# A change to a kernel

A Trainium2 kernel in Tile for eight cores. Each change is traced through the code before it is run; then its result is given, and at the end why.

## The inputs

From the reference program:

~~~python
kernel_name = 'mk_adaln_d1_jaxref_r4_4acef3'
_drawn_inputs = setup_float32
def setup_float32(seed: int=0):
    np.random.seed(seed)
    _w = jnp.asarray
    def _L0_attn_setup():
        import jax, jax.numpy as jnp
        import numpy as np
        import math
        D_MODEL = 512
        NUM_HEADS = 16
        HEAD_DIM = D_MODEL // NUM_HEADS
        key = jax.random.key(0)
        k_x, k_wqkv, k_bqkv, k_wo, k_bo = jax.random.split(key, 5)
        B, S = (2, 512)
        scale = 1.0 / math.sqrt(D_MODEL)
        return {'x': jax.random.normal(k_x, (B, S, D_MODEL), dtype=jnp.float32), 'w_qkv': jax.random.normal(k_wqkv, (3 * D_MODEL, D_MODEL), dtype=jnp.float32) * scale, 'b_qkv': jax.random.normal(k_bqkv, (3 * D_MODEL,), dtype=jnp.float32) * 0.01, 'w_out': jax.random.normal(k_wo, (D_MODEL, D_MODEL), dtype=jnp.float32) * scale, 'b_out': jax.random.normal(k_bo, (D_MODEL,), dtype=jnp.float32) * 0.01}
    _L0_attn_in = _L0_attn_setup()
    def _L0_ffn_setup():
        import jax, jax.numpy as jnp
        import numpy as np
        H = 512
        F = 352
        E = 64
        TOP_K = 6
        CAP = 128
        SCALE = 1.0
        F_SH = 2 * F
        B, S = (1, 512)
        key = jax.random.key(0)
        ks = jax.random.split(key, 8)
        s = 0.02
        return {'hidden_states': jax.random.normal(ks[0], (B, S, H), jnp.float32), 'gate_w': jax.random.normal(ks[1], (E, H), jnp.float32) * s, 'w_gate': jax.random.normal(ks[2], (E, H, F), jnp.float32) * s, 'w_up': jax.random.normal(ks[3], (E, H, F), jnp.float32) * s, 'w_down': jax.random.normal(ks[4], (E, F, H), jnp.float32) * s, 'sh_gate': jax.random.normal(ks[5], (F_SH, H), jnp.float32) * s, 'sh_up': jax.random.normal(ks[6], (F_SH, H), jnp.float32) * s, 'sh_down': jax.random.normal(ks[7], (H, F_SH), jnp.float32) * s}
    _L0_ffn_in = _L0_ffn_setup()
    _L0_c = _w((lambda *s: np.random.randn(*s).astype(np.float32) * 0.05)(2, 512))
    _L0_wmod = _w((lambda *s: np.random.randn(*s).astype(np.float32) * 0.05)(512, 6 * 512) * 512 ** (-0.5))
    _d = {'L0_attn_x': _L0_attn_in['x'], 'L0_attn_w_qkv': _L0_attn_in['w_qkv'], 'L0_attn_b_qkv': _L0_attn_in['b_qkv'], 'L0_attn_w_out': _L0_attn_in['w_out'], 'L0_attn_b_out': _L0_attn_in['b_out'], 'L0_ffn_gate_w': _L0_ffn_in['gate_w'], 'L0_ffn_w_gate': _L0_ffn_in['w_gate'], 'L0_ffn_w_up': _L0_ffn_in['w_up'], 'L0_ffn_w_down': _L0_ffn_in['w_down'], 'L0_ffn_sh_gate': _L0_ffn_in['sh_gate'], 'L0_ffn_sh_up': _L0_ffn_in['sh_up'], 'L0_ffn_sh_down': _L0_ffn_in['sh_down'], 'L0_c': _L0_c, 'L0_wmod': _L0_wmod}
    _x0 = _d['L0_attn_x']
    _d['L0_attn_x'] = jax.random.normal(jax.random.fold_in(jax.random.key(0), 1), (2, 1024, 512), dtype=_x0.dtype)
    del _x0
    return _d
def setup_float32(seed=0):
    import zlib
    import numpy as np
    out = dict(_drawn_inputs(seed))
    spreads = {}
    factors = {'L0_attn_b_qkv': 8.0,
     'L0_attn_b_out': 8.0,
     'L0_ffn_gate_w': 8.0,
     'L0_ffn_w_gate': 8.0,
     'L0_ffn_w_up': 8.0,
     'L0_ffn_w_down': 8.0,
     'L0_ffn_sh_gate': 4.014,
     'L0_ffn_sh_up': 3.924,
     'L0_ffn_sh_down': 3.919}
    for name, (base, spread) in spreads.items():
        noise = np.random.default_rng([zlib.crc32(name.encode()), seed]).standard_normal(out[name].shape)
        drawn = base * np.exp(spread * noise) if base else spread * noise
        out[name] = jnp.asarray(drawn.astype(out[name].dtype))
    for name, factor in factors.items():
        out[name] = (out[name] * factor).astype(out[name].dtype)
    return out
def setup_inputs():
    return {k: jnp.asarray(v).astype(jnp.bfloat16) for k, v in setup_float32(0).items()}
~~~

## The kernel

This version passes the check below. Parts that the changes do not touch are left out, as marked.

~~~python
import contextlib
from concourse import mybir, bass
from concourse.kernels.custom_comms import mesh
G = [list(range(8))]
C8 = ("core_a", "core_b", "hbm")
BF = mybir.dt.bfloat16
F32 = mybir.dt.float32
I32 = mybir.dt.int32
A = mybir.AluOpType
F = mybir.ActivationFunctionType
AX = mybir.AxisListType
def input_shard_spec():
# ... lines 13 to 19 left out
def kernel(tc, ins, outs):
# ... lines 21 to 29 left out
    scale = 32.0 ** -0.5
    V, S, P, T, D = nc.vector, nc.scalar, nc.gpsimd, nc.tensor, nc.sync
# ... lines 32 to 36 left out
    with tc.sbuf_pool(name="k", bufs=1) as k:
        kept = k
# ... lines 39 to 46 left out
        wm5 = kept.tile([128, 4, 1536], BF, name="wm5", tag="wm5")
        wm = early.tile([128, 4, 1536], BF, name="wm")
        wmr = wmod.rearrange("(k p) n -> p k n", p=128)
        def load_wm(m, n=1):
            D.dma_start(out=wm[:, :, m * 512:(m + n) * 512], in_=wmr[:, :, m * 512:(m + n) * 512])
# ... lines 52 to 74 left out
        for m in range(3):
            D.dma_start(out=wm5[:, :, m * 512:(m + 1) * 512], in_=wmr[:, :, (3 + m) * 512:(4 + m) * 512])
        sgn = kept.tile([128, 6, 512], BF, name="sgn", tag="sgn")
        sun = kept.tile([128, 6, 512], BF, name="sun", tag="sun")
        sdn = kept.tile([128, 4, 704], BF, name="sdn")
        for (dst, src) in ((sgn, sg), (sun, su)):
            D.dma_start(out=dst[:, 0:5, :], in_=src[0:640, :].rearrange("(c p) d -> p c d", p=128))
            D.dma_start(out=dst[0:64, 5, :], in_=src[640:704, :])
        D.dma_start(out=sdn[:], in_=sd.rearrange("(c p) f -> p c f", p=128))
        wex = {}
        def load_experts(pool, e0, e1):
            for e in range(e0, e1):
                tg = pool.tile([128, 4, 384], BF, name=f"wg{e}", tag=f"wg{e}")
                tu = pool.tile([128, 4, 384], BF, name=f"wu{e}", tag=f"wu{e}")
# ... lines 89 to 101 stand in the diff
        P.iota(ior[:], pattern=[[1, 128]], base=0, channel_multiplier=0, allow_small_or_imprecise_dtypes=True)
        ioc = k.tile([128, 1], F32, name="ioc")
        P.iota(ioc[:], pattern=[[0, 1]], base=0, channel_multiplier=1, allow_small_or_imprecise_dtypes=True)
        idn = k.tile([128, 128], BF, name="idn")
        V.tensor_scalar(idn[:], ior[:], ioc[:, 0:1], None, op0=A.is_equal)
        half = k.tile([1, 1], BF, name="half")
        P.memset(half[:], 0.5)
        mhalf = k.tile([128, 8], F32, name="mhalf")
        P.memset(mhalf[:], -0.5)
# ... lines 111 to 113 left out
        V.tensor_scalar(cmask[:], ior[:], ioc[:, 0:1], -1e30, op0=A.is_gt, op1=A.mult)
        ei = k.tile([128, 128], I32, name="ei")
        P.iota(ei[:], pattern=[[0, 16], [1, 8]], base=0, channel_multiplier=0)
        pe = k.tile([128, 1], I32, name="pe")
        P.iota(pe[:], pattern=[[0, 1]], base=0, channel_multiplier=1)
        ones = k.tile([128, 128], BF, name="ones")
        P.memset(ones[:], 1.0)
        vv = early.tile([128, 8, 4, 33], BF, name="vv")
        P.memset(vv[:, :, :, 32:33], 1.0)
# ... lines 123 to 125 left out
        same = k.tile([128, 128], F32, name="same")
        mtx = k.tile([128, 128], BF, name="mtx")
        blk = k.tile([128, 8], BF, name="blk")
        def more_constants():
# ... lines 130 to 134 left out
            V.tensor_scalar(tri[:], ior[:], ioc[:, 0:1], None, op0=A.is_ge)
            V.tensor_scalar(hblk[:], ior[:, 0:4], pef[:, 2:3], None, op0=A.is_equal)
        def last_constants():
            V.tensor_scalar(same[:], ei[:], pef[:, 0:1], None, op0=A.is_equal)
            V.scalar_tensor_tensor(mtx[:], ior[:], ioc[:, 0:1], same[:], op0=A.is_gt, op1=A.mult)
            V.tensor_copy(blk[:], same[:, 0:8])
            V.tensor_tensor(pef[:, 1:2], pef[:, 1:2], pef[:, 3:4], op=A.add)
# ... lines 142 to 150 left out
        gaB = k.tile([128, 512], F32, name="gaB")
        sbB = k.tile([128, 512], F32, name="sbB")
        cbB = k.tile([128, 512], F32, name="cbB")
# ... lines 154 to 160 left out
        with tc.psum_pool(name="p1", bufs=1) as pp:
            def gen(shape, dt):
                return pp.tile(shape, dt, name="gen", tag="gen", bufs=2)
            def sst():
                return pp.tile([128, 2, 512], F32, name="ss", tag="ss", bufs=2)
            wmu = gen([128, 512], F32)
# ... lines 167 to 172 left out
            sT = k.tile([128, 4], BF, name="sT")
            sB = k.tile([128, 4, 128], BF, name="sB")
# ... lines 175 to 177 left out
            def silu_c():
                S.activation(ctn[:], crow[:], F.Tanh, scale=0.5)
                V.scalar_tensor_tensor(srow[:], ctn[:], 1.0, crow[:], op0=A.add, op1=A.mult)
                pst = gen([128, 512], F32)
                for q in range(4):
                    T.matmul(pst[:, q:q + 1], srow[0:1, q * 128:(q + 1) * 128], half[:], start=True, stop=True)
                return pst
            def small():
                return pp.tile([128, 512], F32, name="small", tag="pv", bufs=2)
            def modcol(m):
                psm = small()
                for u in range(4):
                    for q in range(4):
                        T.matmul(psm[:, u:u + 1], (wm if m < 3 else wm5)[:, q, m % 3 * 512 + u * 128:m % 3 * 512 + (u + 1) * 128], sT[:, q:q + 1], start=(q == 0), stop=(q == 3))
                return psm
# ... lines 193 to 201 left out
            def stat_s1(t, n):
                for u in range(t, t + n):
                    S.activation(jks[:], xt[:, u, :], F.Identity, accum_out=nm1[:, u:u + 1])
                P.tensor_scalar(nm1b[:, t:t + n], nm1[:, t:t + n], -(512.0 ** -1.5), None, op0=A.mult)
                P.tensor_scalar(nm1[:, t:t + n], nm1[:, t:t + n], -1.0 / 512, None, op0=A.mult)
            def stat_s2(t, n):
                for u in range(t, t + n):
                    S.activation(jks[:], xt[:, u, :], F.Square, bias=nm1b[:, u:u + 1], scale=512.0 ** -0.5, accum_out=mv1[:, u, 1:2])
            def rstd(t, n, mul=1.0):
                P.tensor_scalar(rs1[:, t:t + n], mv1[:, t:t + n, 1], mul, 1e-5, op0=A.mult, op1=A.add)
                P.tensor_tensor(rs1[:, t:t + n], rs1[:, t:t + n], mhalf[:, t:t + n], op=A.pow)
# ... lines 213 to 215 left out
            def norm_b(t, n, eng):
                P.tensor_tensor(nm1[:, t:t + n], nm1[:, t:t + n], rs1[:, t:t + n], op=A.mult)
                for u in range(t, t + n):
                    if eng is S:
                        S.activation(xt[:, u, :], xt[:, u, :], F.Identity, bias=nm1[:, u:u + 1], scale=rs1[:, u:u + 1])
                    else:
                        V.tensor_scalar(xt[:, u, :], xt[:, u, :], rs1[:, u:u + 1], nm1[:, u:u + 1], op0=A.mult, op1=A.add)
            def trans(hf, qs):
                for q in qs:
                    if q != qs[0]:
                        yield
                    ph = gen([128, 512], BF)
                    for t in range(4):
                        T.transpose(ph[:, t * 128:(t + 1) * 128], xt[:, 4 * hf + t, q * 128:(q + 1) * 128], idn[:])
                    if q % 2 == 0:
                        S.copy(hT[:, q, hf * 512:(hf + 1) * 512], ph[:])
                    else:
                        V.tensor_copy(hT[:, q, hf * 512:(hf + 1) * 512], ph[:])
# ... lines 234 to 236 left out
            def qkv_weights():
                pws_ = []
                for h in range(2):
                    tl = sst()
                    for q2 in range(2):
# ... lines 242 to 244 left out
                        pws_.append(pw)
                for q in range(4):
                    S.copy(wqT[:, q], pws_[q])
            def qkv_bias():
                psb = small()
# ... lines 250 to 252 left out
                V.tensor_tensor(bqf[:], psb[:, 0:2], bq[:], op=A.add)
            pqs = {}
            def qk0(j):
                pqs[j] = gen([128, 512], F32)
                for q in range(4):
                    T.matmul(pqs[j][:], wqS[:, q, j, :], hT[:, q, 0:512], start=(q == 0), stop=(q == 3))
            def qk_out(j):
                dst = (qT, kT)[j][:, 0:512]
                if j == 0:
                    S.activation(dst, pqs[j][:], F.Identity, bias=bqf[:, j:j + 1])
                else:
                    V.tensor_scalar(dst, pqs[j][:], bqf[:, j:j + 1], None, op0=A.add)
            def vproj(hf):
                pv_ = gen([128, 4, 128], F32)
                for t in range(4):
                    for q in range(4):
                        T.matmul(pv_[:, t, :], hT[:, q, (4 * hf + t) * 128:(4 * hf + t + 1) * 128], wqS[:, q, 2, :], start=(q == 0), stop=(q == 3))
                return pv_
            def v_out(hf, pv_):
                V.tensor_tensor(vv[:, 4 * hf:4 * hf + 4, :, 0:32], pv_[:].rearrange("p t (h d) -> p t h d", h=4),
                                bvt[:].rearrange("p (h d) -> p h d", h=4).unsqueeze(1).to_broadcast([128, 4, 4, 32]), op=A.add)
# ... lines 274 to 279 left out
            def bound_sq(hf):
                sl = slice(hf * 512, hf * 512 + 512)
                for j, src in ((0, qT), (1, kT)):
                    P.tensor_tensor(sq[:, j, sl], src[:, sl], src[:, sl], op=A.mult)
            def bound_max(j, hf):
                pb = gen([128, 512], F32)
                T.matmul(pb[0:4, :], hblk[:], sq[:, j, hf * 512:hf * 512 + 512], start=True, stop=True)
                yield
                V.reduce_max(mxs[:, j, hf * 4:hf * 4 + 4], pb[0:4, :].rearrange("p (t n) -> p t n", t=4), axis=AX.X)
            def bound_flag():
                V.tensor_tensor_scan(kpm[:], mxs[:, 1, :], mxs[:, 1, :], 0.0, op0=A.max, op1=A.max)
                V.tensor_tensor(kpm[:], mxs[:, 0, :], kpm[:], op=A.mult)
                V.tensor_scalar(mxs[:, 0, :], kpm[:], 3600.0 * 32.0, None, op0=A.is_le, op1=A.add, accum_out=fl[:])
                V.tensor_copy(flb[:], fl[:])
                yield
                yield
                pb = gen([128, 512], F32)
                T.matmul(pb[0:1, 0:1], flb[:], ones[0:4, 0:1], start=True, stop=True)
                yield
                V.tensor_scalar(fi[:], pb[0:1, 0:1], -1.0, 32.0, op0=A.mult, op1=A.add)
            mtmp = {}
# ... lines 301 to 309 stand in the diff
                else:
                    raw = wk.tile([128, 512], F32, name="mraw", tag="mraw", bufs=1)
                    V.tensor_copy(raw[:], pm[:])
                    mg = wk.tile([128, 512], BF, name="mmg", tag="mmg", bufs=1)
                    yield
                    V.tensor_scalar(mg[:], raw[:], 0.0, 2.0, op0=A.is_ge, op1=A.mult)
                    ng = wk.tile([128, 512], F32, name="mng", tag="mng", bufs=1)
                    V.tensor_scalar(ng[:], raw[:], -1.0, 0.25, op0=A.mult, op1=A.max)
                    yield
                    V.tensor_tensor(ng[:], ng[:], raw[:], op=A.max)
                    V.scalar_tensor_tensor(dst[:], mg[:], -1.0, ng[:], op0=A.add, op1=A.mult)
            gac = k.tile([128, 4], F32, name="gac")
            gam = k.tile([128, 2, 4], F32, name="gam")
            def gacol():
                pc = modcol(2)
                yield
                V.tensor_copy(gac[:], pc[:, 0:4])
# ... lines 327 to 329 left out
                V.scalar_tensor_tensor(gac[:], gam[:, 1, :], -1.0, gam[:, 0, :], op0=A.add, op1=A.mult)
                for e in range(4):
                    P.tensor_scalar(won[:, e, :], won[:, e, :], gac[:, e:e + 1], None, op0=A.mult)
            def wo_t(q):
                pw = gen([128, 512], BF)
                for e in range(4):
                    T.transpose(pw[:, e * 128:(e + 1) * 128], won[:, e, q * 128:(q + 1) * 128], idn[:])
                yield
                if q % 2:
                    V.tensor_copy(woT[:, q, :], pw[:])
                else:
                    S.copy(woT[:, q, :], pw[:])
            def xb_f():
                yield
                bof = early.tile([128, 512], F32, name="bof")
                P.tensor_tensor(bof[:], bob[:], gaB[:], op=A.mult)
                for i in range(2):
                    P.tensor_tensor(xb[:, i, :], xo[:, i, :], bof[:], op=A.add)
            def gw_t():
                pw = gen([128, 4, 64], BF)
                for q in range(4):
                    T.transpose(pw[:, q, :], gwn[:, q * 128:(q + 1) * 128], idn[0:64, 0:64])
                yield
                V.tensor_copy(gwT[:], pw[:])
            gwS = k.tile([128, 2, 4, 64], F32, name="gwS")
            csl = k.tile([128, 2, 64], F32, name="csl")
            cbc = k.tile([128, 4], F32, name="cbc")
# ... lines 357 to 368 stand in the diff
            pvs, ats, active = {}, {}, []
            def scores(cc, pr, j, dum=0):
                off = max(0, 128 * (j - 4 * cc))
                w = 512 - off
                q0 = cc * 512 + off
                ss = sst()
                diag = j >= 4 * cc
                for z in range(dum):
                    T.matmul(ss[:, z % 2, :], zz[:, 0:128], zz[:], start=True, stop=True)
                for hh in range(2):
                    hs = slice(64 * pr + 32 * hh, 64 * pr + 32 * hh + 32)
                    T.matmul(ss[:, hh, 0:w], kT[hs, j * 128:(j + 1) * 128], qT[hs, q0:q0 + w], start=True, stop=True)
                pt = wk.tile([128, 2, 512], BF, name="pt", tag="pt", bufs=5)
                S.activation(pt[:, :, 0:w], ss[:, :, 0:w], F.Exp, scale=scale)
                return pt
# ... lines 384 to 386 left out
            def apply_v(cc, pr, j, pt):
# ... lines 388 to 390 left out
                        ats[cc] = wk.tile([128, 4, 4, 32], BF, name="at", tag="at")
# ... lines 392 to 396 left out
                                 start=(j == 0 and a == 0 and hh == 0), stop=(j == 4 * cc + a), skip_group_check=True)
                if j == 4 * cc + 3:
                    fg = finish(cc, pr, pv)
                    if cc == 0 or pr == 0:
                        active.append(fg)
                    else:
                        next(fg)
                        warm(2)
# ... lines 405 to 415 stand in the diff
                V.reciprocal(rc[:], pv[:, :, :, 32])
                V.tensor_tensor(ats[cc][:, :, 2 * pr:2 * pr + 2, :], pv[:, :, :, 0:32], rc[:].unsqueeze(3).to_broadcast([128, 4, 2, 32]), op=A.mult)
                if pr == 1:
                    yield from to_slots(4 * cc, 4, ats[cc][:].rearrange("p a h d -> p a (h d)"))
            def to_slots(t0, n, at):
                yield
                pa_ = gen([128, 512], BF)
                for a in range(n):
                    T.transpose(pa_[:, a * 128:(a + 1) * 128], at[:, a, :], idn[:])
                yield
# ... lines 426 to 430 left out
            pst = silu_c()
            stat_v(0)
            V.tensor_copy(sT[:], pst[:, 0:4])
# ... lines 434 to 442 left out
            norm_b(3, 1, S)
            warm(2)
            pc = modcol(1)
            V.tensor_scalar(modc[:], pc[:, 0:4], 1.0, None, op0=A.add)
# ... lines 447 to 455 left out
            ps = modcol(0)
# ... lines 457 to 461 left out
            P.tensor_copy(sB[:], sT[:].unsqueeze(2).to_broadcast([128, 4, 128]))
            P.tensor_copy(saB[:], sab[:].unsqueeze(2).to_broadcast([128, 4, 128]))
# ... lines 464 to 471 left out
            pvb = small()
# ... lines 473 to 476 left out
            V.tensor_tensor(bvt[:], pvb[:, 128:256], bvB[:], op=A.add)
            rstd(4, 4)
            P.tensor_tensor(nm1[:, 7:8], nm1[:, 7:8], rs1[:, 7:8], op=A.mult)
            norm(4, 3)
            V.tensor_scalar(xt[:, 7, :], xt[:, 7, :], rs1[:, 7:8], nm1[:, 7:8], op0=A.mult, op1=A.add)
            big = early.tile([128, 2048], BF, name="big")
            def late_consts():
                P.memset(onesf[:], 1.0)
                P.memset(big[:, 0:1024], 0.0)
                P.memset(big[:, 1152:2048], -1e30)
                P.tensor_copy(big[:, 1024:1152], cmask[:])
                yield
            def qk1(j):
                pq = gen([128, 512], F32)
                for q in range(4):
                    T.matmul(pq[:], wqS[:, q, j, :], hT[:, q, 512:1024], start=(q == 0), stop=(q == 3))
                    if q % 2:
                        yield
                if j == 0:
                    S.activation(qT[:, 512:1024], pq[:], F.Identity, bias=bqf[:, 0:1])
                else:
                    V.tensor_scalar(kT[:, 512:1024], pq[:], bqf[:, 1:2], None, op0=A.add)
            def v0f():
                pv_ = vproj(0)
                yield
                v_out(0, pv_)
            def v1f():
                pv_ = gen([128, 4, 128], F32)
                for t in range(4):
                    for q in range(4):
                        T.matmul(pv_[:, t, :], hT[:, q, (4 + t) * 128:(5 + t) * 128], wqS[:, q, 2, :], start=(q == 0), stop=(q == 3))
                    if t % 2:
                        yield
                v_out(1, pv_)
                bound_sq(1)
            def bsq(hf):
                bound_sq(hf)
                yield
            def dummies(n):
                warm(n)
                yield
# ... lines 518 to 529 stand in the diff
                active[:] = [f for f in active if next(f, f) is None]
                if len(queue) > 2:
                    un = queue.pop(0)
                    if u > 8:
                        mask(*un)
                    apply_v(*un)
            for un in queue:
                active[:] = [f for f in active if next(f, f) is None]
                mask(*un)
                apply_v(*un)
            assert not active
            ms.close()
            def slow(t):
                at = wk.tile([128, 4, 4, 32], BF, name="at", tag="at")
# ... lines 544 to 546 left out
                for h in range(4):
                    hs = slice(32 * h, 32 * h + 32)
# ... lines 549 to 554 left out
                    V.tensor_scalar(nm[:, 0:1], nm[:, 0:1], -scale, None, op0=A.mult)
                    pt = wk.tile([128, 1024], BF, name="spt", tag="pt", bufs=5)
                    S.activation(pt[:], ss, F.Exp, bias=nm[:, 0:1], scale=scale, accum_out=nm[:, 1:2])
                    V.reciprocal(nm[:, 1:2], nm[:, 1:2])
                    for j0 in range(0, 8, 4):
                        pw = gen([128, 512], BF)
# ... lines 561 to 567 left out
                pa_ = gen([128, 512], BF)
                T.transpose(pa_[:, 0:128], at[:, 0].rearrange("p h d -> p (h d)"), idn[:])
                V.tensor_copy(aT[:, :, bass.ds(t * 128, 128)], pa_[:, 0:128].unsqueeze(1).to_broadcast([128, 2, 128]))
            fv = nc.values_load(fi[0:1, 0:1], min_val=0, max_val=32)
            with tc.If(fv > 0):
                with tc.For_i(0, 8, 1) as t:
                    slow(t)
            E = mybir.EngineType
            ms = contextlib.ExitStack()
# ... lines 577 to 588 stand in the diff
            return pp.tile(shape, dt, name=tag, tag=tag)
        def sgu_t(z, q):
            src, dst = ((sgn, sgT), (sun, suT))[z]
            pw = pst([128, 768], BF, "tp")
            for f in range(6):
                n = 128 if f < 5 else 64
                T.transpose(pw[:, f * 128:f * 128 + n], src[0:n, f, q * 128:(q + 1) * 128], idn[0:n, 0:n])
            S.copy(dst[:, q, :], pw[:, 0:704])
        def sd_t(f, tag):
            n = 128 if f < 5 else 64
            pw = pst([128, 768], BF, tag)
            for q in range(4):
                T.transpose(pw[0:n, q * 128:(q + 1) * 128], sdn[:, q, f * 128:f * 128 + n], idn[:])
            S.copy(sdT[0:n, f, :], pw[0:n, 0:512])
        es.close()
        late = es.enter_context(tc.sbuf_pool(name="late", bufs=1, reuse_waits="tile"))
        es3 = contextlib.ExitStack()
# ... lines 606 to 615 stand in the diff
        st2 = k.tile([128, 2, 6], F32, name="st2")
        mv2 = k.tile([128, 2, 2], F32, name="mv2")
# ... lines 618 to 623 stand in the diff
            pos.append(po)
            for q in range(4):
                T.matmul(po[:], ar[:, bass.ds(b4 + q, 1), i * 128:(i + 1) * 128].rearrange("p a t -> p (a t)"), woT[:, q, :], start=(q == 0), stop=(q == 3))
        def ln_a(i):
            V.tensor_tensor(x1[:, i, :], pos[i][:], xb[:, i, :], op=A.add)
        def ln_b(i):
            V.bn_stats(st2[:, i, :], x1[:, i, :])
            V.bn_aggr(mv2[:, i, :], st2[:, i, :])
# ... lines 632 to 637 stand in the diff
            V.scalar_tensor_tensor(hi[:, i, :], h2[:, i, :], rs2[:, i:i + 1], sbB[:], op0=A.mult, op1=A.add)
        def gb_rows():
            ng = lw.tile([128, 512], F32, name="ng")
            mg = lw.tile([128, 512], BF, name="mg")
            V.tensor_scalar(ng[:], rawg[:], -1.0, 0.25, op0=A.mult, op1=A.max)
            V.tensor_tensor(ng[:], ng[:], rawg[:], op=A.max)
            V.tensor_scalar(mg[:], rawg[:], 0.0, 2.0, op0=A.is_ge, op1=A.mult)
            V.scalar_tensor_tensor(gbB[:], mg[:], -1.0, ng[:], op0=A.add, op1=A.mult)
        cst = contextlib.ExitStack()
        cc = cst.enter_context(tc.collective(replica_groups=G, shared_outs=[Hd[:, :], pwr[:]], sems=3))
        rh0, rpw, rh1 = cc.sems
        pls = []
        def x_t(i):
            pt2 = pst([128, 4, 128], F32, "t4")
            for q in range(4):
                T.transpose(pt2[:, q, :], x1[:, i, q * 128:(q + 1) * 128], idf[:])
            S.copy(hfT[:, i], pt2[:])
        def logits(i):
            pl = pst([128, 512], F32, "pl")
            pls.append(pl)
            for q in range(4):
                T.matmul(pl[:, 0:64], hfT[:, i, q, :], gwS[:, 0, q, :], start=(q == 0), stop=(q == 3))
        lgs, m8s, mks, nms, exs, sms, wws = [], [], [], [], [], [], []
        for i in range(2):
            lgs.append(wl.tile([128, 64], F32, name="lg", tag="lg"))
            m8s.append(wl.tile([128, 8], F32, name="m8", tag="m8"))
            mks.append(wl.tile([128, 64], BF, name="mk", tag="mk"))
            nms.append(wl.tile([128, 1], F32, name="nm", tag="nm"))
            exs.append(wl.tile([128, 64], F32, name="ex", tag="ex"))
            sms.append(wl.tile([128, 1], F32, name="sm", tag="sm"))
            wws.append(wl.tile([128, 64], BF, name="ww", tag="ww"))
        def route(i):
            V.scalar_tensor_tensor(lgs[i][:], csl[:, 0, :], ngm[:, i:i + 1], pls[i][:, 0:64], op0=A.mult, op1=A.add)
            V.scalar_tensor_tensor(lgs[i][:], lgs[i][:], rs2[:, i:i + 1], csl[:, 1, :], op0=A.mult, op1=A.add)
            V.max(m8s[i][:], lgs[i][:])
            V.tensor_scalar(nms[i][:], m8s[i][:, 0:1], -1.0, None, op0=A.mult)
# ... lines 674 to 705 stand in the diff
            pwt = pst([64, 128], BF, "t4")
            T.transpose(pwt[:], wws[i][:], idn[:])
            V.tensor_copy(pws[:, i, 0, :], pls[i][0:64, 128:256])
            S.copy(pws[:, i, 1, :], pwt[:])
        cc.remote_dma_broadcast_einops(pwr[:], pws[:], remote_sem=rpw, rearrange="R (S e) i c t -> S (R i e) c t")
# ... lines 711 to 717 stand in the diff
        shp = {}
        def shared_mm(f, mk_tile):
            n = 128 if f < 5 else 64
            pg = mk_tile()
            for z, wT in enumerate((sgT, suT)):
                for q in range(4):
                    T.matmul(pg[0:n, z, :], wT[:, q, f * 128:f * 128 + n], hiT[:, q, :], start=(q == 0), stop=(q == 3))
            shp[f] = pg
        def shared_a(f):
            n = 128 if f < 5 else 64
            th = k.tile([128, 256], F32, name="th", tag="th", bufs=2)
            S.activation(th[0:n, :], shp[f][0:n, 0, :], F.Tanh, scale=0.5)
            shp[f] = (shp[f], th)
        def shared_v(f):
            n = 128 if f < 5 else 64
            pg, th = shp[f]
            V.scalar_tensor_tensor(th[0:n, :], th[0:n, :], 1.0, pg[0:n, 0, :], op0=A.add, op1=A.mult)
            V.scalar_tensor_tensor(gus[0:n, f, :], th[0:n, :], 0.5, pg[0:n, 1, :], op0=A.mult, op1=A.mult)
        def tp():
            return pst([128, 2, 256], F32, "tp")
        idg = k.tile([128, 8], I32, name="idg")
# ... lines 739 to 741 left out
        bex = k.tile([128, 2], F32, name="bex")
        oh = lw.tile([128, 128], BF, name="oh")
        oha = lw.tile([128, 128], BF, name="oha")
        pE = lw.tile([128, 2, 8, 128], BF, name="pE")
        axE = k.tile([128, 8, 3], BF, name="axE")
        axs = k.tile([128, 8, 3], F32, name="axs")
        thr = k.tile([128, 2, 8], F32, name="thr")
        cnt = k.tile([128, 8], F32, name="cnt")
        tok = k.tile([128, 8], F32, name="tok")
        dmp = k.tile([128, 8], F32, name="dmp")
        ioc2 = k.tile([128, 1], F32, name="ioc2")
        V.tensor_scalar(ioc2[:], ioc[:], 1920.0, None, op0=A.add)
        V.tensor_copy(aux[:, 1:2], pef[:, 1:2])
# ... lines 755 to 760 stand in the diff
        sgu_t(1, 1)
        V.tensor_copy(bex[:, 0:1], pb[:, 0:1])
# ... lines 763 to 774 stand in the diff
        for hf in range(2):
            T.matmul(pr_[hf][:], oh[:], pE[:, 0, 4 * hf:4 * hf + 4, :], start=True, stop=True)
        phs = []
        for i in range(2):
            ph = pst([128, 4, 128], BF, "t4")
# ... lines 780 to 819 stand in the diff
        pw_ = [pst([128, 4, 128], F32, "pl") for _ in range(2)]
        for hf in range(2):
            T.matmul(pw_[hf][:], oh[:], pE[:, 1, 4 * hf:4 * hf + 4, :], start=True, stop=True)
        V.tensor_scalar(dmp[:], axs[:, :, 2], -1.0, 1.0, op0=A.mult, op1=A.add)
        V.scalar_tensor_tensor(tok[:], dmp[:], ioc2[:, 0:1], tok[:], op0=A.mult, op1=A.add)
        V.tensor_copy(ids[:], tok[:])
        def slot_w(e):
            jk = wl.tile([128, 128], BF, name="jk", tag="jk", bufs=4)
            V.scalar_tensor_tensor(jk[:], ior[:], cnt[:, e:e + 1], pw_[e // 4][:, e % 4, :], op0=A.is_equal, op1=A.mult, accum_out=wsl[:, e:e + 1])
# ... lines 829 to 831 left out
        with tc.psum_pool(name="p4", bufs=2, reuse_waits="tile") as pp:
# ... lines 833 to 835 left out
            def up(e):
# ... lines 837 to 840 left out
                S.copy(xgT[:], px[:])
                xgTs[e] = xgT
            def half(e, z, tag):
                ps = pp.tile([128, 3, 128], F32, name=tag)
                for f in range(3):
                    for q in range(4):
                        T.matmul(ps[:, f, :], wex[e][z][:, q, f * 128:(f + 1) * 128], xgTs[e][:, q, :], start=(q == 0), stop=(q == 3))
                return ps
            def gate(e):
                pg = half(e, 0, "pg")
                th = wl.tile([128, 3, 128], F32, name="th2", tag="th2")
                S.activation(th[:], pg[:], F.Tanh, scale=0.5)
                V.scalar_tensor_tensor(th[:], th[:], 1.0, pg[:], op0=A.add, op1=A.mult)
# ... lines 854 to 860 left out
            def down(e):
                pd = pp.tile([128, 512], F32, name="pd")
                for f in range(3):
                    n = 128 if f < 2 else 96
                    T.matmul(pd[:], gu_s[e][0:n, f, :], wex[e][2][0:n, f, :], start=(f == 0), stop=(f == 2))
                dd = wl.tile([128, 512], BF, name="dd", tag="dd", bufs=4)
                S.activation(dd[:], pd[:], F.Copy, scale=wsl[:, e:e + 1])
                P.indirect_dma_start(out=Yd[:, :], out_offset=bass.IndirectOffsetOnAxis(ap=ids[:, e:e + 1], axis=0), in_=dd[:], in_offset=None, compute_op=A.add)
            def sd_l(f):
# ... lines 870 to 873 left out
                S.copy(sdT[0:n, f, :], pw[0:n, 0:512])
# ... lines 875 to 895 left out
        with tc.psum_pool(name="p5", bufs=2, reuse_waits="tile") as pp, \
                tc.collective(replica_groups=G, shared_outs=[yr[:], af[:]], sems=4) as cc:
            sems = cc.sems
            for i in range(2):
                cc.remote_dma_broadcast_einops(yr[:, i], Yd[1024 * i:1024 * (i + 1), :], remote_sem=sems[i], rearrange="R (S p) f -> S p R f", sizes={"p": 128})
# ... lines 901 to 906 left out
            py = [[pp.tile([128, 256], F32, name="py", tag=f"py{i}{z}", bufs=1) for z in range(2)] for i in range(2)]
# ... lines 908 to 912 left out
            for i in range(2):
                cc.wait_inc(sems[i], 16, acquire=[yr[:, i]])
                for z in range(2):
                    c = slice(256 * z, 256 * z + 256)
# ... lines 917 to 920 left out
                    V.tensor_tensor(fin[:, i, c], fm[:], x1[:, i, c], op=A.add)
                cc.remote_dma_broadcast_einops(af[:, i], fin[:, i, :], remote_sem=sems[2 + i], repeat="R p f -> S p R f")
# ... lines 923 to 927 left out
~~~

## The check

Each version is built for the chip and then run in the instruction-level simulator with its race detector on. The run must end, and the outputs must be finite and agree with the reference within bounds. A version can fail by a data race, a semaphore race, a deadlock, NaN or inf, wrong values, a read of memory that it has not written, or a refusal by the build. The simulator fills memory that was never written with NaN and refuses most reads of bytes that still belong to an earlier tile. Tile gives a tile its slot at its first write; tiles of one tag take their slots in the order in which the code first writes them, while other ready work may be reordered; a deadlock over slots is found when the kernel is built. The race detector takes semaphore waits and drains, with what follows from them, as order. Queue order serves between TensorE's matmuls and transposes, except in the row-tile case below; on another engine it does not order a compute instruction's write after an earlier compute instruction's read, whatever the distance. It also counts as data races, when nothing orders them, two engines on one PSUM bank and 32-partition quadrant, reads included; two matmuls from different row tiles of one tiling mode into one bank and quadrant; and two Pool instructions in which different Q7 cores both read or both write the same 16 partitions, the cores being counted from each operand's start partition. A wait on an engine's compute instruction covers its earlier compute instructions. Most reads of SBUF or PSUM bytes last written under another tensor's name are refused, padding included.

## Change 1, to the kernel above

~~~diff
--- before.py
+++ after.py
@@ -89,13 +89,17 @@
                 td = pool.tile([128, 3, 512], BF, name=f"wd{e}", tag=f"wd{e}")
                 load_expert(e, tg, tu, td)
         def load_expert(e, tg, tu, td):
-            P.memset(td[:, 2, 0:1], 0.0)
+            load_gu(e, tg, tu)
+            load_d(e, td)
+            wex[e] = (tg, tu, td)
+        def load_gu(e, tg, tu):
             for (dst, src) in ((tg, w1), (tu, w3)):
                 P.memset(dst[:, :, 351:384], 0.0)
                 D.dma_start(out=dst[:, :, 0:352], in_=src[e].rearrange("(k p) f -> p k f", p=128))
+        def load_d(e, td):
+            P.memset(td[:, 2, 0:1], 0.0)
             D.dma_start(out=td[:, 0:2, :], in_=w2[e, 0:256, :].rearrange("(k p) h -> p k h", p=128))
             D.dma_start(out=td[0:96, 2, :], in_=w2[e, 256:352, :])
-            wex[e] = (tg, tu, td)
         zz = k.tile([128, 512], BF, name="zz")
         V.memset(zz[:], 0.0)
         ior = k.tile([128, 128], F32, name="ior")
@@ -301,9 +305,10 @@
             def modrow(m, dst):
                 pm = gen([128, 512], F32)
                 for q in range(4):
-                    T.matmul(pm[:], sB[:, q, :], wm[:, q, m * 512:(m + 1) * 512], start=(q == 0), stop=(q == 3))
-                    yield
-                if m == 3:
+                    T.matmul(pm[:], sB[:, q, :], (wm if m < 3 else wm5)[:, q, m % 3 * 512:(m % 3 + 1) * 512], start=(q == 0), stop=(q == 3))
+                    if m < 3 or q == 1:
+                        yield
+                if m in (3, 5):
                     V.tensor_copy(dst[:], pm[:])
                 elif m == 4:
                     V.tensor_scalar(dst[:], pm[:], 1.0, None, op0=A.add)
@@ -357,12 +362,19 @@
             sbc = k.tile([128, 4], F32, name="sbc")
             gwR = k.tile([128, 2, 64], F32, name="gwR")
             onesf = k.tile([128, 128], F32, name="onesf")
+            rawg = k.tile([128, 512], F32, name="rawg")
             def gate_cols():
-                pcs = [modcol(m) for m in (4, 3)]
-                S.activation(cbc[:], pcs[0][:, 0:4], F.Identity, bias=onesf[:, 0:1])
-                S.copy(sbc[:], pcs[1][:, 0:4])
+                pc = gen([128, 2, 4], F32)
+                for z, m in enumerate((1, 0)):
+                    for u in range(4):
+                        for q in range(4):
+                            T.matmul(pc[:, z, u:u + 1], wm5[:, q, m * 512 + u * 128:m * 512 + (u + 1) * 128], sT[:, q:q + 1], start=(q == 0), stop=(q == 3))
+                yield
+                V.tensor_scalar(cbc[:], pc[:, 0], 1.0, None, op0=A.add)
+                V.tensor_copy(sbc[:], pc[:, 1])
                 P.tensor_tensor(gwS[:, 0], gwT[:], cbc[:].unsqueeze(2).to_broadcast([128, 4, 64]), op=A.mult)
                 P.tensor_tensor(gwS[:, 1], gwT[:], sbc[:].unsqueeze(2).to_broadcast([128, 4, 64]), op=A.mult)
+            def gate_rows():
                 P.tensor_tensor(gwR[:], gwS[:, :, 0, :], gwS[:, :, 1, :], op=A.add)
                 P.tensor_tensor(gwR[:], gwR[:], gwS[:, :, 2, :], op=A.add)
                 P.tensor_tensor(gwR[:], gwR[:], gwS[:, :, 3, :], op=A.add)
@@ -405,11 +417,6 @@
                         for _ in fg:
                             pass
                         warm(3)
-            def modrow_p(m):
-                pm = small()
-                for q in range(4):
-                    T.matmul(pm[:], sB[:, q, :], wm5[:, q, (m - 3) * 512:(m - 2) * 512], start=(q == 0), stop=(q == 3))
-                return pm
             def finish(cc, pr, pv):
                 yield
                 rc = wk.tile([128, 4, 2], F32, name="rc", tag="rc")
@@ -518,12 +525,12 @@
             fill = {
                 0: [v0f()], 2: [trans(1, (0, 1)), bsq(0)], 3: [trans(1, (2, 3))], 4: [qk1(0)], 6: [qk1(1)],
                 8: [v1f()], 9: [late_consts(), gacol()], 11: [bound_max(0, 0)], 12: [bound_max(1, 0)], 13: [bound_max(0, 1)],
-                14: [bound_max(1, 1)], 15: [modrow(2, gaB)], 16: [bound_flag()], 19: [wo_t(0)], 20: [wo_t(1)], 21: [wo_t(2), xb_f()], 22: [wo_t(3)], 23: [gw_t()],
+                14: [bound_max(1, 1)], 15: [modrow(2, gaB)], 16: [bound_flag(), modrow(4, cbB)], 17: [modrow(3, sbB)], 18: [modrow(5, rawg)], 19: [gw_t()], 20: [wo_t(0)], 21: [wo_t(1), gate_cols()], 22: [wo_t(2), xb_f()], 23: [wo_t(3)],
             }
             units = [(cc, pr, j) for cc in range(2) for pr in range(2) for j in range(4 * cc + 4)]
             queue = []
             for u, un in enumerate(units):
-                queue.append(un + (scores(*un, dum=2 if u == 2 else 1 if u in (3, 10) or u > 14 else 0),))
+                queue.append(un + (scores(*un, dum=2 if u == 2 else 1 if u in (3, 10) or u > 19 else 0),))
                 if 0 < u < 8:
                     mask(*queue[-2])
                 active += fill.get(u, [])
@@ -577,12 +584,7 @@
             ms.enter_context(tc.manual_schedule(engines={E.PE, E.Activation, E.DVE, E.Pool}))
             ar = kept.tile([128, 8, 256], BF, name="ar")
             mesh.tile_mesh_alltoall_device(tc, ar[:], aT[:].rearrange("p b (s t) -> p (b s) t", s=4), "R p S t -> S p R t", replica_groups=G)
-            gate_cols()
             last_constants()
-            onef = onesf
-            rawg = kept.tile([128, 512], F32, name="rawg")
-            pm4 = modrow_p(4)
-            S.activation(cbB[:], pm4[:], F.Identity, bias=onesf[:, 0:1])
         es2 = contextlib.ExitStack()
         pp = es2.enter_context(tc.psum_pool(name="p2", bufs=2, reuse_waits="tile"))
         def pst(shape, dt, tag):
@@ -606,10 +608,15 @@
         lw = es3.enter_context(tc.sbuf_pool(name="lw", bufs=1, reuse_waits="tile"))
         wl = es3.enter_context(tc.sbuf_pool(name="wl", bufs=2, reuse_waits="tile"))
         load_experts(lw, 4, 6)
+        big6 = kept.tile([128, 16, 384], BF, name="big6", tag="wm5")
+        for e in (6, 7):
+            load_gu(e, big6[:, 8 * e - 48:8 * e - 44], big6[:, 8 * e - 44:8 * e - 40])
+        gate_rows()
         k = late
         x1 = k.tile([128, 2, 512], F32, name="x1")
         h2 = lw.tile([128, 2, 512], F32, name="h2")
         ngm = lw.tile([128, 2], F32, name="ngm")
+        nmr = lw.tile([128, 2], F32, name="nmr")
         hi = lw.tile([128, 2, 512], BF, name="hi")
         hfT = lw.tile([128, 2, 4, 128], F32, name="hfT")
         hiT = k.tile([128, 4, 256], BF, name="hiT")
@@ -618,6 +625,12 @@
         rs2 = k.tile([128, 2], F32, name="rs2")
         pws = k.tile([64, 2, 2, 128], BF, name="pws")
         pwr = k.tile([128, 2, 128], BF, name="pwr")
+        sgu_t(0, 0)
+        sgu_t(0, 1)
+        pcl = pst([128, 512], F32, "pl")
+        T.matmul(pcl[:, 0:128], onesf[:], gwR[:].rearrange("p a n -> p (a n)"), start=True, stop=True)
+        S.copy(csl[:].rearrange("p a n -> p (a n)"), pcl[:, 0:128])
+        sgu_t(0, 2)
         pos = []
         for i in range(2):
             po = pst([128, 512], F32, "po")
@@ -632,6 +645,11 @@
             V.tensor_scalar(ngm[:, i:i + 1], mv2[:, i, 0:1], -1.0, None, op0=A.mult)
             P.tensor_scalar(rs2[:, i:i + 1], mv2[:, i, 1:2], 1e-5, None, op0=A.add)
             P.tensor_tensor(rs2[:, i:i + 1], rs2[:, i:i + 1], mhalf[:, i:i + 1], op=A.pow)
+        def ln_p(i):
+            P.tensor_tensor(nmr[:, i:i + 1], ngm[:, i:i + 1], rs2[:, i:i + 1], op=A.mult)
+            S.activation(h2[:, i, :], x1[:, i, :], F.Identity, bias=nmr[:, i:i + 1], scale=rs2[:, i:i + 1])
+            P.tensor_tensor(h2[:, i, :], h2[:, i, :], cbB[:], op=A.mult)
+            P.tensor_tensor(hi[:, i, :], h2[:, i, :], sbB[:], op=A.add)
         def ln_c(i):
             V.scalar_tensor_tensor(h2[:, i, :], x1[:, i, :], mv2[:, i, 0:1], cbB[:], op0=A.subtract, op1=A.mult)
         def ln_d(i):
@@ -674,32 +692,19 @@
             S.activation(exs[i][:], lgs[i][:], F.Exp, bias=nms[i][:, 0:1], accum_out=sms[i][:])
             V.tensor_scalar(mks[i][:], lgs[i][:], m8s[i][:, 5:6], None, op0=A.is_ge)
             T.matmul(pls[i][0:64, 128:256], mks[i][:], tri[:], start=True, stop=True)
-        def modrow_s(m, tag):
-            pm = pst([128, 512], F32, tag)
-            for q in range(4):
-                T.matmul(pm[:], sB[:, q, :], wm5[:, q, (m - 3) * 512:(m - 2) * 512], start=(q == 0), stop=(q == 3))
-            return pm
         ln_a(0)
         x_t(0)
+        ln_a(1)
         ln_b(0)
-        ln_a(1)
-        pcl = pst([128, 512], F32, "pl")
-        T.matmul(pcl[:, 0:128], onesf[:], gwR[:].rearrange("p a n -> p (a n)"), start=True, stop=True)
-        S.copy(csl[:].rearrange("p a n -> p (a n)"), pcl[:, 0:128])
-        pm3 = modrow_s(3, "tp")
-        S.copy(sbB[:], pm3[:])
+        x_t(1)
+        ln_b(1)
         logits(0)
-        x_t(1)
         logits(1)
-        ln_b(1)
-        ln_c(0)
-        ln_d(0)
+        ln_p(0)
         cc.remote_dma_broadcast_einops(Hd[0:1024, :], hi[:, 0, :], remote_sem=rh0, repeat="R p f -> S (R p) f")
-        sgu_t(0, 0)
         route(0)
-        sgu_t(0, 1)
         route(1)
-        sgu_t(0, 2)
+        sgu_t(0, 3)
         for i in range(2):
             V.reciprocal(sms[i][:], sms[i][:])
             V.scalar_tensor_tensor(wws[i][:], exs[i][:], sms[i][:, 0:1], mks[i][:], op0=A.mult, op1=A.mult)
@@ -711,7 +716,6 @@
         ln_c(1)
         ln_d(1)
         cc.remote_dma_broadcast_einops(Hd[1024:2048, :], hi[:, 1, :], remote_sem=rh1, repeat="R p f -> S (R p) f")
-        sgu_t(0, 3)
         sgu_t(1, 0)
         cc.wait_inc(rpw, 16, acquire=[pwr[:]])
         gus = k.tile([128, 6, 256], BF, name="gus")
@@ -755,6 +759,8 @@
         V.tensor_copy(aux[:, 2:3], ones[:, 0:1])
         pb = pst([128, 512], F32, "pl")
         T.matmul(pb[:, 0:1], mtx[:], pwr[:, 0, 127:128], start=True, stop=True)
+        for e in range(4):
+            S.activation(pE[:, 0, e, :], pwr[:, 0, :], F.Copy, scale=same[:, e:e + 1])
         def spread(eng, c, e0):
             eng.tensor_tensor(pE[:, c, e0:e0 + 4, :], pwr[:, c, :].unsqueeze(1).to_broadcast([128, 4, 128]),
                               blk[:, e0:e0 + 4].unsqueeze(2).to_broadcast([128, 4, 128]), op=A.mult)
@@ -763,12 +769,9 @@
         spread(P, 0, 4)
         V.tensor_scalar(oha[:], ior[:], bex[:, 0:1], None, op0=A.is_ge)
         V.tensor_tensor(bex[:, 1:2], bex[:, 0:1], pwr[:, 0, 127:128], op=A.add)
+        V.scalar_tensor_tensor(oh[:], ior[:], bex[:, 1:2], oha[:], op0=A.is_lt, op1=A.mult)
         V.tensor_scalar(aux[:, 0:1], bex[:, 0:1], 255.0, None, op0=A.min)
-        V.scalar_tensor_tensor(oh[:], ior[:], bex[:, 1:2], oha[:], op0=A.is_lt, op1=A.mult)
         V.tensor_tensor(axE[:], blk[:].unsqueeze(2).to_broadcast([128, 8, 3]), aux[:].unsqueeze(1).to_broadcast([128, 8, 3]), op=A.mult)
-        spread(V, 0, 0)
-        spread(P, 1, 0)
-        spread(P, 1, 4)
         pa = pst([128, 8, 3], F32, "pl")
         T.matmul(pa[:], oh[:], axE[:], start=True, stop=True)
         pr_ = [pst([128, 4, 128], F32, "po") for _ in range(2)]
@@ -780,40 +783,42 @@
             phs.append(ph)
             for q in range(4):
                 T.transpose(ph[:, q, :], hi[:, i, q * 128:(q + 1) * 128], idn[:])
+        V.tensor_scalar(thr[:, 0, :], pa[:, :, 0], -1.0, ioc[:, 0:1], op0=A.mult, op1=A.add)
         V.tensor_copy(axs[:], pa[:])
-        V.tensor_scalar(thr[:, 0, :], axs[:, :, 0], -1.0, ioc[:, 0:1], op0=A.mult, op1=A.add)
         V.tensor_scalar(thr[:, 1, :], thr[:, 0, :], 0.5, None, op0=A.add)
+        def tokens(e0, e1):
+            sl = slice(e0, e1)
+            if e0 >= 4:
+                V.tensor_scalar(cnt[:, sl], cnt[:, sl], 0.5, 64.0, op0=A.mult, op1=A.add)
+            V.scalar_tensor_tensor(tok[:, sl], axs[:, sl, 1], 128.0, cnt[:, sl], op0=A.mult, op1=A.add)
+            V.tensor_copy(idg[:, sl], tok[:, sl])
         for e in range(4):
             jk = wl.tile([128, 128], BF, name="jk", tag="jk", bufs=4)
             V.tensor_scalar(jk[:], pr_[0][:, e, :], thr[:, 0, e:e + 1], None, op0=A.is_le, op1=A.add, accum_out=cnt[:, e:e + 1])
+            if e == 1:
+                tokens(0, 2)
+        tokens(2, 4)
         for e in range(4, 8):
             jk = wl.tile([128, 128], BF, name="jka", tag="jka", bufs=4)
             S.activation(jk[:], pr_[1][:, e - 4, :], F.Sign, scale=-1.0, bias=thr[:, 1, e:e + 1], accum_out=cnt[:, e:e + 1])
         xgs = []
-        def tokens(hf):
-            sl = slice(4 * hf, 4 * hf + 4)
-            if hf:
-                V.tensor_scalar(cnt[:, sl], cnt[:, sl], 0.5, 64.0, op0=A.mult, op1=A.add)
-            V.scalar_tensor_tensor(tok[:, sl], axs[:, sl, 1], 128.0, cnt[:, sl], op0=A.mult, op1=A.add)
-            V.tensor_copy(idg[:, sl], tok[:, sl])
-        tokens(0)
         for i in range(2):
             V.tensor_copy(hiT[:, :, i * 128:(i + 1) * 128], phs[i][:])
+        spread(V, 1, 0)
+        spread(V, 1, 4)
+        tokens(4, 8)
         sgu_t(1, 2)
         sgu_t(1, 3)
-        pm5 = modrow_s(5, "tp")
-        S.copy(rawg[:], pm5[:])
-        tokens(1)
         cc.wait_inc(rh0, 16, acquire=[Hd[0:1024, :]])
         cc.wait_inc(rh1, 16, acquire=[Hd[1024:2048, :]])
         cst.close()
         for e in range(8):
             if e == 2:
-                big6 = kept.tile([128, 16, 384], BF, name="big6", tag="wm5")
                 bigd = kept.tile([128, 6, 512], BF, name="bigd", tag="sun")
-                load_expert(6, big6[:, 0:4], big6[:, 4:8], bigd[:, 0:3])
-            if e == 4:
-                load_expert(7, big6[:, 8:12], big6[:, 12:16], bigd[:, 3:6])
+            if e in (2, 4):
+                n = 6 + e // 4
+                load_d(n, bigd[:, 3 * n - 18:3 * n - 15])
+                wex[n] = (big6[:, 8 * n - 48:8 * n - 44], big6[:, 8 * n - 44:8 * n - 40], bigd[:, 3 * n - 18:3 * n - 15])
             xg = wl.tile([128, 512], BF, name="xg", tag="xg", bufs=8)
             xgs.append(xg)
             P.indirect_dma_start(out=xg[:], out_offset=None, in_=Hd[:, :], in_offset=bass.IndirectOffsetOnAxis(ap=idg[:, e:e + 1], axis=0))
~~~

### Trace

1. Hunks in order.
 - `load_expert` splits into `load_gu` and `load_d`.
 - `modrow` picks `wm` or `wm5`, yields less for m≥3, and gives rows 3 and 5 a plain copy.
 - `gate_cols` becomes a generator with one `gen` PSUM tile; `gate_rows` splits off; `rawg` is allocated earlier.
 - `modrow_p` goes.
 - The fill table adds `modrow(4)`, `modrow(3)`, `modrow(5)` and `gate_cols()` at u=16, 17, 18, 21, and moves `gw_t` and `wo_t`.
 - The post-attention row work goes.
 - `big6` (tag `wm5`) is loaded earlier, and `nmr` is new.
 - `pcl` and three `sgu_t` calls move up.
 - `ln_p` on ScalarE and Pool replaces `ln_c(0)`, `ln_d(0)`.
 - `modrow_s` goes.
 - `pE[:, 0, 0:4]` is written by ScalarE; `thr` reads `pa` directly; `tokens` takes ranges.
 - Experts 6 and 7 load their down weights separately.

2. Loader split. `load_expert` still sets `wex[e]`, and memset and DMA cover the same columns: 351:384, then 0:352. For experts 6 and 7, `8 * e - 48` gives 0 and 8, so the slices are 0:4, 4:8 and 8:12, 12:16. `3 * n - 18` gives 0 and 3. `n = 6 + e // 4` gives 6 at e=2 and 7 at e=4. The indices agree with the removed lines.

3. `modrow` indices. m=3, 4, 5 give `m % 3` = 0, 1, 2 in `wm5`, which holds mod columns 3..5 at offsets 0, 512, 1024. m=2 reads `wm` at 1024:1536. m=4 adds 1.0 as the removed bias of ones did. `gbB` still reads `rawg`, now written by `modrow(5, rawg)`. Values agree.

4. `gen` slots: `pp.tile(shape, dt, name="gen", tag="gen", bufs=2)`. Do more than two tiles ever live at once? The stepping line is `active[:] = [f for f in active if next(f, f) is None]`, oldest first, after `active += fill.get(u, [])`.
 - u=14: `bound_max(1, 1)` writes its tile; u=15: `reduce_max` ends it.
 - u=15: `modrow(2)` takes slot A, q=0, yields, since `m < 3` yields after every q.
 - u=16: `modrow(2)` q=1. `bound_flag` does its vector work up to its first yield. `modrow(4)` takes slot B, q=0 and q=1, yields.
 - u=17: `modrow(2)` q=2. `bound_flag` reaches its second yield. `modrow(4)` does q=2, q=3 and its `V.tensor_scalar`, freeing B. `modrow(3)` takes B, q=0, q=1, yields.
 - u=18, order `modrow(2)`, `bound_flag`, `modrow(3)`, the finish of (1,0), `modrow(5)`: `modrow(2)` does q=3 and yields, with its reader `V.tensor_copy(raw[:], pm[:])` only due at u=19. `bound_flag` then does `pb = gen([128, 512], F32)` and `T.matmul(pb[0:1, 0:1], flb[:], ones[0:4, 0:1], ...)`. A is held by `modrow(2)`, B by `modrow(3)`, which still owes q=2 and q=3. A third tile is wanted.

5. Can that third first write get a slot? In code order on TensorE: `modrow(2)` q=3, the `pb` matmul, `modrow(3)` q=2 and q=3. On VectorE: `V.tensor_copy(dst[:], pm[:])` of `modrow(3)` in u=18, then the `raw` copy of `modrow(2)` in u=19.
 - Slot B is freed after the `sbB` copy, which needs q=3, which sits behind the `pb` matmul on TensorE.
 - Slot A is freed after the `raw` copy, which sits on VectorE behind the `sbB` copy.
 - Both releases therefore depend on the `pb` matmul, which waits for one of them. In code order this is a closed cycle.

6. Could the scheduler move `modrow(3)` q=2, q=3 ahead of `pb`, or the `raw` copy ahead of the `sbB` copy? A free schedule could, since q=2, q=3 are not first writes and write another tile than `pb`. The stretch is closed by `ms.close()` just after the loop. The later `ms` enters `tc.manual_schedule(engines={E.PE, E.Activation, E.DVE, E.Pool})`. The line that opens the first `ms` is left out. The hand-interleaved generators, with `dum` and `warm` matmuls, suggest that code order is issue order. With TensorE and VectorE fixed to code order, the cycle stands.

7. Did the old table meet this? `modrow(2)` was at 15 and `bound_flag` at 16, with nothing else taking `gen` until `wo_t(0)` at 19. At u=18 there were two tiles, A for `modrow(2)` and B for `pb`. At u=19 the `raw` copy and the `fi` read preceded `wo_t(0)`. Two slots sufficed; the third tile is new.

8. Remaining fill. u=18, `modrow(5)` would come after the `sbB` copy; u=19, `gw_t` after the copies of `modrow(2)` and `modrow(5)`; u=21, the `wo_t(0)` copy precedes `wo_t(1)`, then `gate_cols` takes the second slot. u=22: both read before `wo_t(2)`. Only u=18 overfills.

9. `gate_cols` inputs: `gwT` is copied at u=20, `gwS` products are issued at u=22, and `wm5` and `sT` are written long before. Each column group finishes before the next `start`, so the bank-wide clearing of written bits that the Trainium skill's PSUM page describes harms no open group.

10. `big6` takes `wm5`'s slot. All `wm5` readers (modrow, gate_cols) now come in the attention part, before the first `load_gu` write in code order, so the release can be met.

11. Later accesses. `ln_p` uses Pool only on SBUF tiles, and `nmr` is written before its read. `pE[:, 0, 0:4]` gets `pwr * same[:, e]`, matching `blk`, since `blk` is a copy of `same[:, 0:8]`. `spread(V, 1, ...)` fills half 1 before the `pw_` matmuls. `thr` takes one PSUM input on VectorE and a pointer scalar in SBUF. `tokens(0, 2)` follows counts 0 and 1, and `axs` is copied first. `pcl` is drained by `S.copy` before the two `pl` tiles of the logits need it. No fault here.

12. Weighing. No data fault was found; the riskiest item is the slot cycle at u=18, `pb` against `modrow(2)` and `modrow(3)` on two `gen` buffers. It depends on the first `ms` fixing the order on TensorE and VectorE, which the printed structure strongly suggests. The forecast is a deadlock over slots found at build.

Verdict before the run: it deadlocks (chance of passing: 20 in 100).

### Result

The version deadlocked.

~~~text
concourse.bass_interp.DeadlockException: Deadlock detected!
Tile gen_813 (needed by I-814, InstMatmult from kernel.py::301) is waiting for a slot of tag 'gen' (without tag= or offset=, a tile's tag is its name) of pool 'p1' (bufs=2); all of that tag's slots are held by gen_765, gen_801.
Tile bigd_1505 (needed by I-1507, InstDMACopy from kernel.py::101) is waiting for a slot of tag 'sun' of pool 'k' (bufs=1); all of that tag's slots are held by sun_143.
If the tiles on a line above must be live at the same time, raise bufs= for their tag or give some of them another tag.
Core 0, ins I-815, InstMatmult from kernel.py::308 deadlocked waiting for instruction I-814, InstMatmult from kernel.py::301 to start in instruction I-815
Core 0, ins I-816, InstMatmult from kernel.py::308 deadlocked waiting for instruction I-815, InstMatmult from kernel.py::308 to start in instruction I-816
Core 0, ins I-817, InstTensorCopy from kernel.py::312 deadlocked waiting for instruction I-816, InstMatmult from kernel.py::308 to complete in instruction I-817
Core 0, ins I-819, InstMatmult from kernel.py::308 deadlocked waiting for instruction I-814, InstMatmult from kernel.py::301 to start in instruction I-819
Core 0, ins I-819, InstMatmult from kernel.py::308 deadlocked waiting for instruction I-816, InstMatmult from kernel.py::308 to start in instruction I-819
Core 0, ins I-822, InstMatmult from kernel.py::408 deadlocked waiting for instruction I-820, InstMatmult from kernel.py::308 to start in instruction I-822
Core 0, ins I-823, InstMatmult from kernel.py::408 deadlocked waiting for instruction I-822, InstMatmult from kernel.py::408 to start in instruction I-823
Core 0, ins I-824, InstMatmult from kernel.py::408 deadlocked waiting for instruction I-822, InstMatmult from kernels/tile
~~~

## Trying a fix

Steps 4 to 6 found it: gen_813 is `pb` of `bound_flag` (line 301); the holders gen_765 and gen_801 are the tiles of `modrow(2)` and `modrow(3)` (lines 308, 312). `pb` must come after the `raw` copy, so `bound_flag` starts one unit later. bigd_1505 only waits downstream; the message is cut.

~~~diff
--- before.py
+++ after.py
@@ -526,5 +526,5 @@
                 0: [v0f()], 2: [trans(1, (0, 1)), bsq(0)], 3: [trans(1, (2, 3))], 4: [qk1(0)], 6: [qk1(1)],
                 8: [v1f()], 9: [late_consts(), gacol()], 11: [bound_max(0, 0)], 12: [bound_max(1, 0)], 13: [bound_max(0, 1)],
-                14: [bound_max(1, 1)], 15: [modrow(2, gaB)], 16: [bound_flag(), modrow(4, cbB)], 17: [modrow(3, sbB)], 18: [modrow(5, rawg)], 19: [gw_t()], 20: [wo_t(0)], 21: [wo_t(1), gate_cols()], 22: [wo_t(2), xb_f()], 23: [wo_t(3)],
+                14: [bound_max(1, 1)], 15: [modrow(2, gaB)], 16: [modrow(4, cbB)], 17: [bound_flag(), modrow(3, sbB)], 18: [modrow(5, rawg)], 19: [gw_t()], 20: [wo_t(0)], 21: [wo_t(1), gate_cols()], 22: [wo_t(2), xb_f()], 23: [wo_t(3)],
             }
             units = [(cc, pr, j) for cc in range(2) for pr in range(2) for j in range(4 * cc + 4)]
~~~

At u=19 `modrow(2)` copies to `raw` before `pb` is written, and `modrow(5)` copies before `gw_t` takes the other slot. At u=20 `pb` and the tile of `gw_t` are read before `wo_t(0)` writes, so two slots suffice, and `fi` is ready before the loop ends. No storage is added. The remaining risk is a fault after attention that the deadlock hid, such as in the early `big6` load or the new normalisation path; a pass is more likely than not. Chance of passing: 80 in 100.

The patched version passed the check.

The pass confirms that two `gen` slots suffice once `bound_flag` starts at u=17; the patched version was not run on a chip. The patch cures the fault and gives up only the old place of the flag work, with `fi` one unit later. "`pb` must come after the `raw` copy" is too strong: `modrow(3)` started at u=19, after that copy and the read of `pb`, would also leave `pb` a slot at u=18. No other printed place needs mending.

## Why change 1 failed

The rule is that a tile waits for a free slot of its tag at its first write, and that in a stretch of fixed order the engine keeps code order behind that write; the waits in the message show both for TensorE. A third tile alone would only wait. It deadlocks here because the last accesses of both holders come to depend on instructions behind that first write. The old table protected these lines by opening no `gen` tile between `modrow(2)` at u=15 and `wo_t(0)` at u=19 except `pb` itself. The `bigd_1505` wait went away with the first fault, so it was a consequence.

On a chip. The build stops while the instructions are being ordered, so no program exists and nothing reaches a chip.

The trace in hindsight. Steps 4 and 5 decided it, and both hold, as does the recount of the old table in step 7. Step 6 rested on the left-out line that opens the first `ms`, so fixed code order was a guess there; the message settles it for TensorE, where I-815 waits for I-814 to start. That the `raw` copy is held behind the `sbB` copy (I-817) on VectorE is still inferred, since the printed part of the message does not show that wait. The pass of the patched version also bears out the view of steps 9 to 11 that the rest of the change holds no fault that the check finds.

To carry over. When generators that share a two-slot PSUM tag are interleaved by hand in fixed code order, count at every step the tiles written whose last read is still to come. Include those held across yields by generators that were already in the table. Where one tile too many is wanted, see whether some holder can be released without any instruction that stands behind the waiting write; if none can, it is a deadlock.
